# A change to a kernel

A Trainium2 kernel in raw Bass. Each change is traced through the code before it is run; then its result is given, and at the end why.

## The inputs

From the reference program:

~~~python
kernel_name = 'mk_xattn_ffn_d1_seqx_r8_7d802f'
~~~

The reference program's inputs, by name, type and shape:

~~~text
x: float32 [8, 56, 128]
ctx_768: float32 [8, 1500, 96]
L0_xattn_Wq: float32 [128, 512]
L0_xattn_Wk: float32 [96, 512]
L0_xattn_Wv: float32 [96, 512]
L0_xattn_Wout: float32 [512, 128]
L0_xattn_bout: float32 [128]
L0_ffn_clip_x: float32 [1]
L0_ffn_clip_down: float32 [1]
L0_ffn_w_gate: float32 [352, 128]
L0_ffn_w_up: float32 [352, 128]
L0_ffn_w_down: float32 [128, 352]
~~~

## The kernel

This version passes the check below. Parts that the changes do not touch are left out, as marked.

~~~python
import concourse.bass as bass
from concourse import mybir
from contextlib import ExitStack
F32 = mybir.dt.float32
F32R = mybir.dt.float32r
BF16 = mybir.dt.bfloat16
ACT = mybir.ActivationFunctionType
ALU = mybir.AluOpType
AX = mybir.AxisListType
B, S, D = 8, 56, 128
M, C = 1500, 96
H, DH = 8, 64
F = 352
KT = 125
T = M // KT
HQ = H * S
G = 4
GQ = HQ // G
MC = 500
NM = M // MC
CHUNKS = G * NM
PAIRS = B // 2
TOK = 2 * S
ALLTOK = B * S
LAG = 3
RING = 4
SCALE = DH ** -0.5
EPS = 1e-5
QMAX = 127.0
ROUND = 1.5 * 2.0 ** 23
FT = [(0, 128), (128, 128), (256, 96)]
def program(nc, x_d, ctxT_d, ctx_d, wqT_d, wkT_d, wvT_d, wout_d, bout_d, clipx_d, clipd_d,
            wg_d, wu_d, wd_d, out_d):
    stack = ExitStack()
    with stack:
        def sb(name, shape, dt=F32):
            return stack.enter_context(nc.sbuf_tensor(name, shape, dt))
        def ps(name, cols=512, dt=F32):
            return stack.enter_context(nc.psum_tensor(name, [128, cols], dt))
        def sem(name):
            return stack.enter_context(nc.semaphore(name))
        ident = sb("ident", [128, 128])
# ... lines 43 to 45 left out
        wqk = sb("wqk", [D, H, C])
        wvo = sb("wvo", [C, H, D])
        bout = sb("bout", [TOK, D])
        clips = sb("clips", [128, 2])
        sig127 = sb("sig127", [128, 2])
        x_in = sb("x_in", [TOK, PAIRS, D])
        xb = sb("xb", [TOK, PAIRS, D])
# ... lines 53 to 59 left out
        xnT = sb("xnT", [D, ALLTOK])
        x1_now = sb("x1_now", [TOK, D])
        x1 = sb("x1", [TOK, PAIRS, D])
        xh = sb("xh", [TOK, PAIRS, D])
        stats2, mv2 = sb("stats2", [TOK, 6]), sb("mv2", [TOK, 2])
        veps2, rstd2, nt2 = sb("veps2", [TOK, 1]), sb("rstd2", [TOK, 1]), sb("nt2", [TOK, 1])
        q_hi = sb("q_hi", [C, B, HQ], F32R)
        q_lo = sb("q_lo", [C, B, HQ], F32R)
        q_now = [sb(f"q_now{p}", [C + 1, HQ], F32R) for p in range(2)]
# ... lines 69 to 75 left out
        maxima = [sb(f"maxima{p}", [GQ, G]) for p in range(2)]
# ... lines 77 to 79 left out
        den_t = sb("den_t", [32, HQ])
        inv_t = sb("inv_t", [C, HQ // 32])
        inv = sb("inv", [C, HQ])
        attn = sb("attn", [C, H, 2, S])
# ... lines 84 to 92 left out
        wscale, winv = sb("wscale", [128, 7]), sb("winv", [128, 7])
        xmax = sb("xmax", [TOK, PAIRS])
        xmax1 = sb("xmax1", [TOK, 1])
        xs = sb("xs", [128, 3])
        xscale = sb("xscale", [128, 6])
# ... lines 98 to 102 left out
        hmax = sb("hmax", [128, 3])
# ... lines 104 to 109 left out
        p_s = [ps(f"p_s{i}") for i in range(2)]
        p_m = ps("p_m", NM * 512)
        p_o = [ps(f"p_o{i}") for i in range(2)]
        p_x = ps("p_x")
        p_mb = [p_m[:, 512 * i:512 * i + 512] for i in range(NM)]
        q_banks = [p_s[0], p_s[1], p_o[0], p_o[1]]
        g_banks = [p_s[0], p_s[1], p_x]
        u_banks = p_mb
        names = """x_loaded qk_loaded vo_loaded bias_loaded ffn_loaded ident_made consts_made
            ln_step pow_made xn_made xnT_made xnT_copied wqk_made wqk_copied wvo_made wvo_copied
            q_made q_hi_made q_lo_made ones_made q_copied
            ctxT_hi_made ctxT_lo_made ctx_hi_made ctx_lo_made
            max_scored chunk_max_made max_made scored exp_made lo_made pv_done norm_step attn_made
            projected x1_made ln2_step veps2_made pow2_made xh_made
            w_step w_step2 warm_made w_quantised wT_made wT_copied clip_exp clip_step
            xhT_made xhT_copied xmax_step xmax_spread x_quantised gate_made up_made silu_made h_step
            hmax_ready hmax_spread h_step2 q_full_made last_attn_made x1T_made x1T_copied h_quantised y_made y_step out_stored act_warm""".split()
        sems = {n: sem(n) for n in names}
        s = type("Sems", (), sems)
        ctxT_loaded = [sem(f"ctxT_loaded{p}") for p in range(2)]
        ctx_loaded = [sem(f"ctx_loaded{p}") for p in range(2)]
        max_moved = [sem(f"max_moved{p}") for p in range(2)]
        block = stack.enter_context(nc.Block())
        def batches(eng, batch):
            batch(0, 0, 0, True, False)
            with eng.Fori(1, PAIRS) as i:
                batch(2 * i - 1, 1, i - 1, False, False)
                batch(2 * i, 0, i, False, False)
            batch(B - 1, 1, PAIRS - 1, False, True)
        @block.sync
        def _(sp):
            def load_ctx(b, par, half):
                sp.dma_start(ctxT_in[par][:, :], ctxT_d[bass.ds(b, 1), :, :].rearrange("o c m -> (o c) m"))\
                    .then_inc(ctxT_loaded[par], 16)
                sp.dma_start(ctx_in[par][:, :, :].rearrange("k t c -> k (t c)"),
                             ctx_d[bass.ds(b, 1), :, :].rearrange("o k n -> (o k) n"))\
                    .then_inc(ctx_loaded[par], 16)
            def move_max(b, par):
                for g in range(G):
                    sp.wait_ge(s.max_made, G * b + g + 1)
                    sp.dma_start(q_now[par][C:C + 1, g * GQ:(g + 1) * GQ].bitcast(F32),
                                 maxima[par][:, g:g + 1]).then_inc(max_moved[par], 16)
            sp.dma_start(x_in[:, :, :], x_d).then_inc(s.x_loaded, 16)
            sp.dma_start(wqT[:, :, :], wqT_d).then_inc(s.qk_loaded, 16)
            load_ctx(0, 0, 0)
            sp.wait_ge(s.qk_loaded, 32)
            load_ctx(1, 1, 0)
            sp.dma_start(wg[:, 0:2, :], wg_d[0:256, :].rearrange("(t p) h -> p t h", p=128)).then_inc(s.ffn_loaded, 16)
            sp.dma_start(wg[0:96, 2, :], wg_d[256:F, :]).then_inc(s.ffn_loaded, 16)
            sp.dma_start(wu[:, 0:2, :], wu_d[0:256, :].rearrange("(t p) h -> p t h", p=128)).then_inc(s.ffn_loaded, 16)
            sp.dma_start(wu[0:96, 2, :], wu_d[256:F, :]).then_inc(s.ffn_loaded, 16)
            sp.dma_start(wd[:, :], wd_d).then_inc(s.ffn_loaded, 16)
            move_max(0, 0)
            def load_second_next(b, par, half):
                sp.wait_ge(s.ctxT_lo_made, b + 1)
                sp.wait_ge(s.ctx_lo_made, b + 1)
                load_ctx(b + 2, par, half)
            load_second_next(0, 0, 0)
            move_max(1, 1)
# ... lines 169 to 180 left out
        def _(pool):
            pool.memset(ident[:, :], 0.0).then_inc(s.ident_made, 1)
            pool.wait_ge(s.ident_made, 1)
            pool.memset(minus_half[:, :], -0.5).then_inc(s.consts_made, 1)
# ... lines 185 to 187 left out
            pool.wait_ge(s.ident_made, 2)
            pool.tensor_copy(ident16[:, :], ident[:, :]).then_inc(s.ident_made, 1)
            pool.wait_ge(s.ident_made, 3)
            pool.wait_ge(s.ln_step, 3)
# ... lines 192 to 198 left out
            for h in range(H):
                pool.wait_ge(s.q_full_made, h + 1)
                pool.tensor_tensor(q_lo[:, :, h * S:(h + 1) * S],
                                   e_full[0:C, h % RING, :].rearrange("p (b i) -> p b i", i=S),
                                   q_hi[:, :, h * S:(h + 1) * S], ALU.subtract).then_inc(s.q_lo_made, 1)
            def batch(b, par, half, first, last):
                for t in range(T):
                    n = T * b + t
                    k = t % RING
                    pool.wait_ge(s.exp_made, 2 * n + 2)
                    pool.tensor_tensor(e_lo[:, k, :], e_full[:, k, :], e_hi[:, k, :], ALU.subtract)\
                        .then_inc(s.lo_made, 1)
                    if not first and not last and par == 0 and t == 10:
                        pool.wait_ge(s.veps2_made, half)
                        pool.tensor_tensor(rstd2[:, :], veps2[:, :], minus_half[:, 0:1], ALU.pow)\
                            .then_inc(s.pow2_made, 1)
            batches(pool, batch)
            pool.wait_ge(s.veps2_made, PAIRS)
            pool.tensor_tensor(rstd2[:, :], veps2[:, :], minus_half[:, 0:1], ALU.pow).then_inc(s.pow2_made, 1)
        @block.scalar
        def _(act):
            act.wait_ge(s.warm_made, 1)
            act.activation(warm[:, :], warm[:, :], ACT.Exp).then_inc(s.act_warm, 1)
            act.dma_start(wkT[:, :, :], wkT_d).then_inc(s.qk_loaded, 16)
            act.dma_start(clips[:, 0:1], clipx_d).then_inc(s.bias_loaded, 16)
            act.dma_start(clips[:, 1:2], clipd_d).then_inc(s.bias_loaded, 16)
            act.dma_start(bout[:, :], bout_d).then_inc(s.bias_loaded, 16)
            act.dma_start(wvT[:, :, :], wvT_d).then_inc(s.vo_loaded, 16)
            act.dma_start(wout[:, :, :], wout_d).then_inc(s.vo_loaded, 16)
            act.wait_ge(s.bias_loaded, 48)
            act.activation(sig127[:, :], clips[:, :], ACT.Exp, scale=-1.0).then_inc(s.clip_exp, 1)
            for k in range(2):
                act.wait_ge(s.wqk_made, k + 1)
                act.activation(wqk[:, 4 * k:4 * k + 4, :],
                               p_mb[k][:, 0:4 * C].rearrange("p (h c) -> p h c", c=C), ACT.Copy)\
                    .then_inc(s.wqk_copied, 1)
            act.wait_ge(s.xnT_made, 1)
            act.activation(xnT[:, :], p_x[:, 0:ALLTOK], ACT.Copy).then_inc(s.xnT_copied, 1)
            for h in range(H):
                q_psum = q_banks[h % 4][0:C, 0:ALLTOK]
                act.wait_ge(s.q_made, h + 1)
                act.activation(q_hi[:, :, h * S:(h + 1) * S], q_psum.rearrange("p (b i) -> p b i", i=S), ACT.Copy)\
                    .then_inc(s.q_hi_made, 1)
                if h >= RING:
                    act.wait_ge(s.q_lo_made, h - RING + 1)
                act.activation(e_full[0:C, h % RING, :], q_psum, ACT.Copy).then_inc(s.q_full_made, 1)
                if h % 2:
                    act.wait_ge(s.q_hi_made, h + 1)
                    cols = slice((h - 1) * S, (h + 1) * S)
                    act.activation(q_now[0][0:C, cols], q_hi[:, 0, cols], ACT.Copy).then_inc(s.q_copied, 1)
            def copy_q(b, par):
                act.activation(q_now[par][0:C, :], q_hi[:, bass.ds(b, 1), :].rearrange("c o n -> c (o n)"),
                               ACT.Copy).then_inc(s.q_copied, 1)
            def split_ctx_hi(b, par, half, part):
                if part == 0:
                    act.wait_ge(ctx_loaded[par], 16 * half + 16)
                tiles = slice(part * 3, part * 3 + 3)
                act.activation(ctx_hi[par][:, tiles, 0:C], ctx_in[par][:, tiles, :], ACT.Copy)\
                    .then_inc(s.ctx_hi_made, 1)
            def batch(b, par, half, first, last):
                if not last:
                    copy_q(b + 1, 1 - par)
                for t in range(T):
                    n = T * b + t
                    k = t % RING
                    if first and t in (2, 6):
                        part = t // 4
                        act.wait_ge(s.wvo_made, part + 1)
                        act.activation(wvo[:, 4 * part:4 * part + 4, :],
                                       p_x[0:C, 0:4 * D].rearrange("p (h c) -> p h c", c=D), ACT.Copy)\
                            .then_inc(s.wvo_copied, 1)
                    if not last and t in (4, 6, 8, 10):
                        split_ctx_hi(b + 1, 1 - par, half + par, t // 2 - 2)
                    act.wait_ge(s.scored, n + 1)
                    if not (first and t < RING):
                        act.wait_ge(s.pv_done, n - RING + 1)
                    act.activation(e_hi[:, k, :], p_s[t % 2][0:KT, 0:HQ], ACT.Exp, scale=SCALE)\
                        .then_inc(s.exp_made, 1)
                    act.activation(e_full[:, k, :], p_s[t % 2][0:KT, 0:HQ], ACT.Exp, scale=SCALE)\
                        .then_inc(s.exp_made, 1)
            batches(act, batch)
            act.activation(warm[:, :], sig127[0:1, :], ACT.Silu).then_inc(s.act_warm, 1)
            act.wait_ge(s.xhT_made, 1)
            act.activation(xhT[:, :], p_s[1][:, 0:ALLTOK], ACT.Copy).then_inc(s.xhT_copied, 1)
            act.wait_ge(s.x1T_made, 1)
            act.activation(x1T[:, :], p_s[0][:, 0:ALLTOK], ACT.Copy).then_inc(s.x1T_copied, 1)
            act.wait_ge(s.xmax_step, 5)
            for f, (f0, fn) in enumerate(FT):
                act.wait_ge(s.gate_made, f + 1)
                act.activation(silu[0:fn, f, :], g_banks[f][0:fn, 0:ALLTOK], ACT.Silu,
                               scale=xscale[0:fn, f:f + 1]).then_inc(s.silu_made, 1)
        @block.vector
        def _(dve):
            dve.memset(warm[:, :], 0.0).then_inc(s.warm_made, 1)
            dve.memset(wmax[:, :], 1.0).then_inc(s.w_step, 1)
            dve.wait_ge(s.x_loaded, 16)
            for p in range(PAIRS):
# ... lines 296 to 301 left out
            dve.wait_ge(s.ln_step, 2)
            dve.tensor_scalar(veps[:, :], mv[:, :, 1], EPS, None, ALU.add).then_inc(s.ln_step, 1)
            dve.wait_ge(s.ln_step, 3)
            dve.wait_ge(s.pow_made, 1)
            newton(dve, rstd[:, :], nt[:, :], veps[:, :], s.ln_step, 3)
            for p in range(PAIRS):
                dve.tensor_scalar(xn[:, p, :], x_in[:, p, :], mv[:, p, 0:1], rstd[:, p:p + 1],
                                  ALU.subtract, ALU.mult).then_inc(s.xn_made, 1)
            def split_ctxT_hi(b, par, half, first=False):
                dve.wait_ge(ctxT_loaded[par], 16 * half + 16)
                if not first:
                    dve.wait_ge(s.scored, T * (b - 1))
                dve.tensor_copy(ctxT_hi[par][0:C, :], ctxT_in[par][:, :]).then_inc(s.ctxT_hi_made, 1)
            def split_ctxT_lo(b, par):
                dve.wait_ge(s.ctxT_hi_made, b + 1)
                dve.tensor_tensor(ctxT_lo[par][:, :], ctxT_in[par][:, :], ctxT_hi[par][0:C, :], ALU.subtract)\
                    .then_inc(s.ctxT_lo_made, 1)
            def split_ctx_lo(b, par):
                dve.wait_ge(s.ctx_hi_made, 4 * (b + 1))
                dve.tensor_tensor(ctx_lo[par][:, :, :], ctx_in[par][:, :, :], ctx_hi[par][:, :, 0:C],
                                  ALU.subtract).then_inc(s.ctx_lo_made, 1)
            def chunk(b, c):
                dve.wait_ge(s.max_scored, CHUNKS * b + c + 1)
                dve.reduce_max(chunk_max[:, c // NM, c % NM:c % NM + 1], p_mb[c % NM][0:GQ, 0:MC], AX.X)\
                    .then_inc(s.chunk_max_made, 1)
            def group(b, par, g):
                dve.wait_ge(s.chunk_max_made, CHUNKS * b + NM * g + NM)
                dve.reduce_max(maxima[par][:, g:g + 1], chunk_max[:, g, :], AX.X).then_inc(s.max_made, 1)
            split_ctxT_hi(0, 0, 0, True)
            for c in range(CHUNKS):
                chunk(0, c)
                if c >= NM and c % NM == 0:
                    group(0, 0, c // NM - 1)
            group(0, 0, G - 1)
            split_ctxT_lo(0, 0)
            dve.wait_ge(ctx_loaded[0], 16)
            dve.tensor_copy(ctx_hi[0][:, :, 0:C], ctx_in[0][:, :, :]).then_inc(s.ctx_hi_made, 4)
            split_ctx_lo(0, 0)
            def normalise(b, par, step):
                done = 5 * b
                if step == 0:
                    dve.wait_ge(s.pv_done, T * b + T)
                    dve.transpose(den_t[:, :], p_o[par][C:128, 0:HQ]).then_inc(s.norm_step, 1)
                elif step == 1:
                    dve.wait_ge(s.norm_step, done + 1)
                    dve.reciprocal(inv_t[0:32, :], den_t[:, :].rearrange("p (k j) -> p k j", j=32)[:, :, 0])\
                        .then_inc(s.norm_step, 1)
                elif step == 2:
                    dve.wait_ge(s.norm_step, done + 2)
                    dve.tensor_copy(inv_t[32:64, :], inv_t[0:32, :]).then_inc(s.norm_step, 1)
                    dve.tensor_copy(inv_t[64:96, :], inv_t[0:32, :]).then_inc(s.norm_step, 1)
                elif step == 3:
                    dve.wait_ge(s.norm_step, done + 4)
                    dve.transpose(inv[:, :], inv_t[:, :].unsqueeze(2).to_broadcast([C, HQ // 32, 32]))\
                        .then_inc(s.norm_step, 1)
                else:
                    dve.wait_ge(s.norm_step, done + 5)
                    dve.tensor_tensor(attn[:, :, par, :], p_o[par][0:C, 0:HQ].rearrange("p (h i) -> p h i", i=S),
                                      inv[:, :].rearrange("p (h i) -> p h i", i=S), ALU.mult)\
                        .then_inc(s.attn_made, 1)
            def normalise_last():
                base, par = 5 * (B - 1), 1
                dve.wait_ge(s.pv_done, T * B)
                for half in range(2):
                    cols = slice(half * (HQ // 2), (half + 1) * (HQ // 2))
                    blocks = slice(half * (HQ // 64), (half + 1) * (HQ // 64))
                    heads = slice(half * (H // 2), (half + 1) * (H // 2))
                    dve.transpose(den_t[:, cols], p_o[par][C:128, cols]).then_inc(s.norm_step, 1)
                    dve.wait_ge(s.norm_step, base + 1)
                    dve.reciprocal(inv_t[0:32, blocks],
                                   den_t[:, cols].rearrange("p (k j) -> p k j", j=32)[:, :, 0]).then_inc(s.norm_step, 1)
                    dve.wait_ge(s.norm_step, base + 2)
                    dve.tensor_copy(inv_t[32:64, blocks], inv_t[0:32, blocks]).then_inc(s.norm_step, 1)
                    dve.tensor_copy(inv_t[64:96, blocks], inv_t[0:32, blocks]).then_inc(s.norm_step, 1)
                    dve.wait_ge(s.norm_step, base + 4)
                    dve.transpose(inv[:, cols], inv_t[:, blocks].unsqueeze(2).to_broadcast([C, HQ // 64, 32]))\
                        .then_inc(s.norm_step, 1)
                    dve.wait_ge(s.norm_step, base + 5)
                    dve.tensor_tensor(attn[:, heads, par, :], p_o[par][0:C, cols].rearrange("p (h i) -> p h i", i=S),
                                      inv[:, cols].rearrange("p (h i) -> p h i", i=S), ALU.mult)\
                        .then_inc(s.last_attn_made, 1)
                    base += 5
            def residual(p, step):
                if step == 0:
                    dve.wait_ge(s.projected, p + 1)
                    dve.tensor_tensor(x1_now[:, :], p_x[0:TOK, 0:D],
                                      xb[:, bass.ds(p, 1), :].rearrange("t o n -> t (o n)"), ALU.add)\
                        .then_inc(s.x1_made, 1)
                elif step == 1:
                    dve.wait_ge(s.x1_made, p + 1)
                    dve.bn_stats(stats2[:, :], x1_now[:, :]).then_inc(s.ln2_step, 1)
                elif step == 2:
                    dve.wait_ge(s.ln2_step, 6 * p + 1)
                    dve.tensor_scalar(x1[:, bass.ds(p, 1), :].rearrange("t o n -> t (o n)"), x1_now[:, :],
                                      1.0, None, ALU.mult)
                    dve.bn_aggr(mv2[:, :], stats2[:, :]).then_inc(s.ln2_step, 1)
                else:
                    dve.wait_ge(s.ln2_step, 6 * p + 2)
                    dve.tensor_scalar(veps2[:, :], mv2[:, 1:2], EPS, None, ALU.add).then_inc(s.veps2_made, 1)
            def layernorm2(p):
                dve.wait_ge(s.pow2_made, p + 1)
                newton(dve, rstd2[:, :], nt2[:, :], veps2[:, :], s.ln2_step, 6 * p + 2)
                dve.tensor_scalar(xh[:, bass.ds(p, 1), :].rearrange("t o n -> t (o n)"), x1_now[:, :],
                                  mv2[:, 0:1], rstd2[:, :], ALU.subtract, ALU.mult).then_inc(s.xh_made, 1)
            dve.memset(hmax[:, :], 0.0).then_inc(s.attn_made, 1)
            dve.wait_ge(s.bias_loaded, 48)
            dve.tensor_tensor(xb[:, :, :], x_in[:, :, :],
                              bout[:, :].unsqueeze(1).to_broadcast([TOK, PAIRS, D]), ALU.add)
            dve.wait_ge(s.clip_exp, 1)
            dve.tensor_scalar(sig127[:, :], sig127[:, :], 1.0, QMAX, ALU.add, ALU.mult).then_inc(s.clip_step, 1)
            dve.wait_ge(s.clip_step, 1)
            dve.reciprocal(sig127[:, :], sig127[:, :]).then_inc(s.clip_step, 1)
            def quantise_weights():
                dve.wait_ge(s.ffn_loaded, 80)
                for k, w in ((0, wg), (3, wu)):
                    dve.reduce_max(wmax[:, k:k + 2], w[:, 0:2, :], AX.X, apply_absolute_value=True)
                    dve.reduce_max(wmax[0:96, k + 2:k + 3], w[0:96, 2, :], AX.X, apply_absolute_value=True)
                dve.reduce_max(wmax[:, 6:7], wd[:, :], AX.X, apply_absolute_value=True).then_inc(s.w_step, 1)
                dve.wait_ge(s.w_step, 2)
                dve.tensor_scalar(wscale[:, :], wmax[:, :], 1.0 / QMAX, None, ALU.mult).then_inc(s.w_step, 1)
                dve.wait_ge(s.w_step, 3)
                dve.reciprocal(winv[:, :], wscale[:, :]).then_inc(s.w_step, 1)
                dve.wait_ge(s.w_step, 4)
                jobs = [(w[0:fn, f, :], q[0:fn, f, :], winv[0:fn, k + f:k + f + 1], slice((k + f) * D, (k + f + 1) * D))
                        for k, w, q in ((0, wg, wg_q), (3, wu, wu_q)) for f, (_, fn) in enumerate(FT)]
                jobs += [(wd[:, :], wd_q[:, :], winv[:, 6:7], slice(6 * D, 6 * D + F))]
                for w, q, r, cols in jobs:
                    dve.tensor_scalar(wt1[0:w.shape[0], cols], w, r, ROUND, ALU.mult, ALU.add).then_inc(s.w_step, 1)
                for n, (w, q, r, cols) in enumerate(jobs):
                    fn = w.shape[0]
                    dve.wait_ge(s.w_step, 5 + n)
                    dve.tensor_scalar(wt2[0:fn, cols], wt1[0:fn, cols], ROUND, QMAX, ALU.subtract, ALU.min)\
                        .then_inc(s.w_step2, 1)
                for n, (w, q, r, cols) in enumerate(jobs):
                    dve.wait_ge(s.w_step2, 1 + n)
                    dve.tensor_scalar(q, wt2[0:w.shape[0], cols], -QMAX - 1, None, ALU.max)\
                        .then_inc(s.w_quantised, 1)
            def copy_weights():
                src = p_x[:, :].bitcast(BF16)
                for k, dst in enumerate((wgT[:, :], wuT[:, :], wdT[:, :, :])):
                    dve.wait_ge(s.wT_made, k + 1)
                    if k < 2:
                        dve.tensor_copy(dst, src[:, 0:F]).then_inc(s.wT_copied, 1)
                    else:
                        dve.tensor_copy(dst[:, 0:2, :], src[:, 0:2 * D].rearrange("p (f n) -> p f n", n=D))
                        dve.tensor_copy(dst[0:96, 2, :], src[0:96, 2 * D:3 * D]).then_inc(s.wT_copied, 1)
            def batch(b, par, half, first, last):
                nxt, nhalf = b + 1, half + par
                if last:
                    for step in range(5):
                        normalise(b - 1, 1 - par, step)
                    quantise_weights()
                    copy_weights()
                    return
                split_ctxT_hi(nxt, 1 - par, nhalf, first)
                for c in range(CHUNKS):
                    chunk(nxt, c)
                    if not first and 2 <= c <= 6:
                        normalise(b - 1, 1 - par, c - 2)
                    if not first and par == 0 and 8 <= c:
                        residual(half - 1, c - 8)
                    if c >= NM and c % NM == 0:
                        group(nxt, 1 - par, c // NM - 1)
                group(nxt, 1 - par, G - 1)
                split_ctxT_lo(nxt, 1 - par)
                if not first and par == 0:
                    layernorm2(half - 1)
                split_ctx_lo(nxt, 1 - par)
            batches(dve, batch)
            dve.reduce_max(xmax[:, 0:3], xh[:, 0:3, :], AX.X, apply_absolute_value=True)
            normalise_last()
            for step in range(4):
                residual(PAIRS - 1, step)
            layernorm2(PAIRS - 1)
            dve.wait_ge(s.xh_made, PAIRS)
            dve.reduce_max(xmax[:, 3:4], xh[:, 3, :], AX.X, apply_absolute_value=True).then_inc(s.xmax_step, 1)
            dve.wait_ge(s.xmax_step, 1)
            dve.reduce_max(xmax1[:, :], xmax[:, :], AX.X).then_inc(s.xmax_step, 1)
            dve.wait_ge(s.xmax_spread, 1)
            dve.reduce_max(xs[:, 0:1], p_mb[0][:, 0:TOK], AX.X).then_inc(s.xmax_step, 1)
            dve.wait_ge(s.xmax_step, 3)
            dve.tensor_scalar(xs[:, 1:2], xs[:, 0:1], sig127[:, 0:1], None, ALU.mult).then_inc(s.xmax_step, 1)
            dve.wait_ge(s.xmax_step, 4)
            dve.reciprocal(xs[:, 2:3], xs[:, 1:2])
            dve.tensor_scalar(xscale[:, :], wscale[:, 0:6], xs[:, 1:2], None, ALU.mult).then_inc(s.xmax_step, 1)
            dve.wait_ge(s.xmax_step, 5)
            dve.wait_ge(s.xhT_copied, 1)
            dve.tensor_scalar(xt1[:, :], xhT[:, :], xs[:, 2:3], ROUND, ALU.mult, ALU.add).then_inc(s.xmax_step, 1)
            dve.wait_ge(s.xmax_step, 6)
            dve.tensor_scalar(xt2[:, :], xt1[:, :], ROUND, QMAX, ALU.subtract, ALU.min).then_inc(s.xmax_step, 1)
            dve.wait_ge(s.xmax_step, 7)
            dve.tensor_scalar(xq[:, :], xt2[:, :], -QMAX - 1, None, ALU.max).then_inc(s.x_quantised, 1)
            for f, (_, fn) in enumerate(FT):
                dve.wait_ge(s.up_made, f + 1)
                dve.wait_ge(s.silu_made, f + 1)
                dve.scalar_tensor_tensor(hh[0:fn, f, :], u_banks[f][0:fn, 0:ALLTOK], xscale[0:fn, 3 + f:4 + f],
                                         silu[0:fn, f, :], ALU.mult, ALU.mult).then_inc(s.h_step, 1)
                dve.wait_ge(s.h_step, f + 1)
                last = dve.reduce_max(hmax[0:fn, f:f + 1], hh[0:fn, f, :], AX.X, apply_absolute_value=True)
            last.then_inc(s.h_step, 1)
            dve.wait_ge(s.h_step, 4)
            dve.reduce_max(hmax1[:, :], hmax[:, :], AX.X).then_inc(s.hmax_ready, 1)
            dve.wait_ge(s.hmax_spread, 1)
            dve.reduce_max(hs[:, 0:1], p_o[0][:, 0:128], AX.X).then_inc(s.h_step, 1)
            dve.wait_ge(s.h_step, 5)
            dve.tensor_scalar(hs[:, 1:2], hs[:, 0:1], sig127[:, 1:2], None, ALU.mult).then_inc(s.h_step, 1)
            dve.wait_ge(s.h_step, 6)
            dve.reciprocal(hs[:, 2:3], hs[:, 1:2]).then_inc(s.h_step, 1)
            dve.wait_ge(s.h_step, 7)
            for k, (fn, tiles) in enumerate(((128, slice(0, 2)), (96, slice(2, 3)))):
                dve.tensor_scalar(ht1[0:fn, tiles, :], hh[0:fn, tiles, :], hs[0:fn, 2:3], ROUND, ALU.mult, ALU.add)\
                    .then_inc(s.h_step, 1)
            dve.tensor_tensor(hs[:, 0:1], hs[:, 1:2], wscale[:, 6:7], ALU.mult).then_inc(s.y_step, 1)
            for k, (fn, tiles) in enumerate(((128, slice(0, 2)), (96, slice(2, 3)))):
# ... lines 516 to 527 left out
        def _(pe):
# ... lines 529 to 541 left out
            def max_chunk(b, par, c, first=False):
                g, k = c // NM, c % NM
                if c == 0:
                    pe.wait_ge(s.ctxT_hi_made, b + 1)
                if first or c == 0:
                    pe.wait_ge(s.q_copied, g + 1 if first else b + G)
                if not (first and c < NM):
                    pe.wait_ge(s.chunk_max_made, CHUNKS * b + c - NM + 1)
                pe.matmul(p_mb[k][0:GQ, 0:MC], q_now[par][0:C, g * GQ:(g + 1) * GQ],
                          ctxT_hi[par][0:C, k * MC:(k + 1) * MC], start=True, stop=True).then_inc(s.max_scored, 1)
# ... lines 552 to 564 left out
            def weighted(b, par, t, early=False):
                n = T * b + t
                k = t % RING
                if t == 0:
                    pe.wait_ge(s.ctx_lo_made, b + 1)
                    if not early:
                        pe.wait_ge(s.attn_made, b)
                pe.wait_ge(s.exp_made, 2 * n + 1)
                pe.matmul(p_o[par][:, 0:HQ], ctx_hi[par][:, t, :], e_hi[:, k, :], start=(t == 0), stop=False,
                          skip_group_check=True)
                pe.matmul(p_o[par][0:C, 0:HQ], ctx_lo[par][:, t, :], e_hi[:, k, :], start=False, stop=False,
                          skip_group_check=True)
                pe.wait_ge(s.lo_made, n + 1)
                pe.matmul(p_o[par][:, 0:HQ], ctx_hi[par][:, t, :], e_lo[:, k, :], start=False, stop=(t == T - 1),
                          skip_group_check=True).then_inc(s.pv_done, 1)
            def project(p, static=False):
                pe.wait_ge(s.attn_made, 2 * p + 3)
                for h in range(H):
                    last = pe.matmul(p_x[0:TOK, 0:D], attn[:, h, :, :].rearrange("c b i -> c (b i)"), wvo[:, h, :],
                                     start=(h == 0), stop=(h == H - 1))
                last.then_inc(s.projected, 1)
            def project_last(p):
                for h in range(H):
                    pe.wait_ge(s.last_attn_made, 1 + h // 4)
                    last = pe.matmul(p_x[0:TOK, 0:D], attn[:, h, :, :].rearrange("c b i -> c (b i)"), wvo[:, h, :],
                                     start=(h == 0), stop=(h == H - 1))
                last.then_inc(s.projected, 1)
            def weights_vo(k):
                if k == 0:
                    pe.wait_ge(s.vo_loaded, 32)
                else:
                    pe.wait_ge(s.wvo_copied, k)
                for j in range(4):
                    last = pe.matmul(p_x[0:C, j * D:(j + 1) * D], wvT[:, 4 * k + j, :], wout[:, 4 * k + j, :],
                                     start=True, stop=True)
                last.then_inc(s.wvo_made, 1)
            def transpose_weights(k):
                if k == 0:
                    pe.wait_ge(s.w_quantised, 7)
                else:
                    pe.wait_ge(s.wT_copied, k)
                o = p_x[:, :].bitcast(BF16)
                for f, (f0, fn) in enumerate(FT):
                    if k < 2:
                        last = pe.transpose(o[:, f0:f0 + fn], (wg_q, wu_q)[k][0:fn, f, :], ident16[0:fn, 0:fn])
                    else:
                        last = pe.transpose(o[0:fn, f * D:(f + 1) * D], wd_q[:, f0:f0 + fn], ident16[:, :])
                last.then_inc(s.wT_made, 1)
            def query(h):
                if h >= 4:
                    pe.wait_ge(s.q_full_made, h - 3)
                pe.matmul(q_banks[h % 4][0:C, 0:ALLTOK], wqk[:, h, :], xnT[:, :], start=True, stop=True)\
                    .then_inc(s.q_made, 1)
            for h in range(3):
                query(h)
            for g in range(G):
                for h in (2 * g + 3, 2 * g + 4):
                    if h < H:
                        query(h)
                for k in range(NM):
                    max_chunk(0, 0, NM * g + k, first=True)
            pe.wait_ge(s.q_lo_made, H)
            pe.wait_ge(s.ones_made, 4)
            def batch(b, par, half, first, last):
                for t in range(T):
                    scores(b, par, half, t, first)
                    if not last and 1 <= t <= 8:
                        for c in range(3 * t // 2 - 1, 3 * (t + 1) // 2 - 1):
                            max_chunk(b + 1, 1 - par, c)
                    if not first and par == 0 and t == 6:
                        project(half - 1)
                    if first and t in (1, 5):
                        weights_vo(t // 4)
                    if last and t in (9, 10, 11):
                        transpose_weights(t - 9)
                    if t >= LAG:
                        weighted(b, par, t - LAG, early=first)
                    elif not first:
                        weighted(b - 1, 1 - par, T - LAG + t)
            batch(0, 0, 0, True, False)
            with pe.Fori(1, PAIRS) as i:
                batch(2 * i - 1, 1, i - 1, False, False)
                batch(2 * i, 0, i, False, False)
            batch(B - 1, 1, PAIRS - 1, False, True)
            for t in range(T - LAG, T):
                weighted(B - 1, 1, t)
            project_last(PAIRS - 1)
            for p in range(PAIRS):
                pe.wait_ge(s.xh_made, p + 1)
                last = pe.transpose(p_s[1][:, p * TOK:(p + 1) * TOK], xh[:, p, :], ident[0:TOK, 0:TOK])
            last.then_inc(s.xhT_made, 1)
            pe.wait_ge(s.xmax_step, 2)
            pe.matmul(p_mb[0][:, 0:TOK], xmax1[:, 0:1].to_broadcast([TOK, 128]), ident[0:TOK, 0:TOK],
                      start=True, stop=True).then_inc(s.xmax_spread, 1)
            for p in range(PAIRS):
                last = pe.transpose(p_s[0][:, p * TOK:(p + 1) * TOK], x1[:, p, :], ident[0:TOK, 0:TOK])
            last.then_inc(s.x1T_made, 1)
            pe.wait_ge(s.x1T_copied, 1)
            pe.wait_ge(s.x_quantised, 1)
            for f, (f0, fn) in enumerate(FT):
                pe.matmul(g_banks[f][0:fn, 0:ALLTOK], wgT[:, f0:f0 + fn], xq[:, :], start=True, stop=True)\
                    .then_inc(s.gate_made, 1)
                pe.matmul(u_banks[f][0:fn, 0:ALLTOK], wuT[:, f0:f0 + fn], xq[:, :], start=True, stop=True)\
                    .then_inc(s.up_made, 1)
            pe.wait_ge(s.hmax_ready, 1)
            pe.matmul(p_o[0][:, 0:128], hmax1[:, 0:1].to_broadcast([128, 128]), ident[:, :],
                      start=True, stop=True).then_inc(s.hmax_spread, 1)
            pe.wait_ge(s.h_quantised, 2)
            for f, (f0, fn) in enumerate(FT):
                last = pe.matmul(p_o[1][:, 0:ALLTOK], wdT[0:fn, f, :], hq[0:fn, f, :], start=(f == 0), stop=(f == 2))
            last.then_inc(s.y_made, 1)
def newton(dve, r, t, v, step, n):
    dve.tensor_tensor(t, r, r, ALU.mult).then_inc(step, 1)
    dve.wait_ge(step, n + 1)
    dve.tensor_tensor(t, t, v, ALU.mult).then_inc(step, 1)
    dve.wait_ge(step, n + 2)
    dve.tensor_scalar(t, t, -0.5, 1.5, ALU.mult, ALU.add).then_inc(step, 1)
    dve.wait_ge(step, n + 3)
    dve.tensor_tensor(r, r, t, ALU.mult).then_inc(step, 1)
    dve.wait_ge(step, n + 4)
def kernel(x, ctx_768, L0_xattn_Wq, L0_xattn_Wk, L0_xattn_Wv, L0_xattn_Wout, L0_xattn_bout,
# ... lines 686 to 706 left out
    args = [nc.dram_tensor(k, v.shape, mybir.dt.from_np(v.dtype), kind="ExternalInput").ap() for k, v in arrays.items()]
    out = nc.dram_tensor("out_d", (D, ALLTOK), F32, kind="ExternalOutput").ap()
# ... lines 709 to 713 left out
~~~

## The check

Each version is built for the chip and then run in the instruction-level simulator with its race detector on. The run must end, and the outputs must be finite and agree with the reference within bounds. A version can fail by a data race, a semaphore race, a deadlock, NaN or inf, wrong values, a read of memory that it has not written, or a refusal by the build. The simulator fills memory that was never written with NaN and refuses most reads of bytes that still belong to an earlier tile.

## Change 1, to the kernel above

~~~diff
--- before.py
+++ after.py
@@ -23,6 +23,7 @@
 TOK = 2 * S
 ALLTOK = B * S
 LAG = 3
+CTX_STEPS = (4, 6, 7, 9)
 RING = 4
 SCALE = DH ** -0.5
 EPS = 1e-5
@@ -121,8 +122,8 @@
             ctxT_hi_made ctxT_lo_made ctx_hi_made ctx_lo_made
             max_scored chunk_max_made max_made scored exp_made lo_made pv_done norm_step attn_made
             projected x1_made ln2_step veps2_made pow2_made xh_made
-            w_step w_step2 warm_made w_quantised wT_made wT_copied clip_exp clip_step
-            xhT_made xhT_copied xmax_step xmax_spread x_quantised gate_made up_made silu_made h_step
+            w_step w_step2 warm_made first_q_made row_made w_quantised wT_made wT_copied clip_exp clip_step
+            xhT_made xhT_copied xmax_step xmax3_step xscale_made xmax_spread x_quantised gate_made up_made silu_made h_step
             hmax_ready hmax_spread h_step2 q_full_made last_attn_made x1T_made x1T_copied h_quantised y_made y_step out_stored act_warm""".split()
         sems = {n: sem(n) for n in names}
         s = type("Sems", (), sems)
@@ -159,7 +160,6 @@
             sp.dma_start(wu[:, 0:2, :], wu_d[0:256, :].rearrange("(t p) h -> p t h", p=128)).then_inc(s.ffn_loaded, 16)
             sp.dma_start(wu[0:96, 2, :], wu_d[256:F, :]).then_inc(s.ffn_loaded, 16)
             sp.dma_start(wd[:, :], wd_d).then_inc(s.ffn_loaded, 16)
-            move_max(0, 0)
             def load_second_next(b, par, half):
                 sp.wait_ge(s.ctxT_lo_made, b + 1)
                 sp.wait_ge(s.ctx_lo_made, b + 1)
@@ -208,7 +208,7 @@
                     pool.wait_ge(s.exp_made, 2 * n + 2)
                     pool.tensor_tensor(e_lo[:, k, :], e_full[:, k, :], e_hi[:, k, :], ALU.subtract)\
                         .then_inc(s.lo_made, 1)
-                    if not first and not last and par == 0 and t == 10:
+                    if not first and not last and par == 0 and t == 8:
                         pool.wait_ge(s.veps2_made, half)
                         pool.tensor_tensor(rstd2[:, :], veps2[:, :], minus_half[:, 0:1], ALU.pow)\
                             .then_inc(s.pow2_made, 1)
@@ -234,6 +234,10 @@
                     .then_inc(s.wqk_copied, 1)
             act.wait_ge(s.xnT_made, 1)
             act.activation(xnT[:, :], p_x[:, 0:ALLTOK], ACT.Copy).then_inc(s.xnT_copied, 1)
+            for g in range(G):
+                act.wait_ge(s.first_q_made, g + 1)
+                act.activation(q_now[0][0:C, g * GQ:(g + 1) * GQ], q_banks[g][0:C, 0:GQ], ACT.Copy)\
+                    .then_inc(s.q_copied, 1)
             for h in range(H):
                 q_psum = q_banks[h % 4][0:C, 0:ALLTOK]
                 act.wait_ge(s.q_made, h + 1)
@@ -242,10 +246,8 @@
                 if h >= RING:
                     act.wait_ge(s.q_lo_made, h - RING + 1)
                 act.activation(e_full[0:C, h % RING, :], q_psum, ACT.Copy).then_inc(s.q_full_made, 1)
-                if h % 2:
-                    act.wait_ge(s.q_hi_made, h + 1)
-                    cols = slice((h - 1) * S, (h + 1) * S)
-                    act.activation(q_now[0][0:C, cols], q_hi[:, 0, cols], ACT.Copy).then_inc(s.q_copied, 1)
+            act.wait_ge(s.row_made, 1)
+            act.activation(q_now[0][C:C + 1, :], p_x[C:C + 1, 0:HQ], ACT.Copy).then_inc(max_moved[0], 16 * G)
             def copy_q(b, par):
                 act.activation(q_now[par][0:C, :], q_hi[:, bass.ds(b, 1), :].rearrange("c o n -> c (o n)"),
                                ACT.Copy).then_inc(s.q_copied, 1)
@@ -267,8 +269,8 @@
                         act.activation(wvo[:, 4 * part:4 * part + 4, :],
                                        p_x[0:C, 0:4 * D].rearrange("p (h c) -> p h c", c=D), ACT.Copy)\
                             .then_inc(s.wvo_copied, 1)
-                    if not last and t in (4, 6, 8, 10):
-                        split_ctx_hi(b + 1, 1 - par, half + par, t // 2 - 2)
+                    if not last and t in CTX_STEPS:
+                        split_ctx_hi(b + 1, 1 - par, half + par, CTX_STEPS.index(t))
                     act.wait_ge(s.scored, n + 1)
                     if not (first and t < RING):
                         act.wait_ge(s.pv_done, n - RING + 1)
@@ -282,7 +284,7 @@
             act.activation(xhT[:, :], p_s[1][:, 0:ALLTOK], ACT.Copy).then_inc(s.xhT_copied, 1)
             act.wait_ge(s.x1T_made, 1)
             act.activation(x1T[:, :], p_s[0][:, 0:ALLTOK], ACT.Copy).then_inc(s.x1T_copied, 1)
-            act.wait_ge(s.xmax_step, 5)
+            act.wait_ge(s.xscale_made, 1)
             for f, (f0, fn) in enumerate(FT):
                 act.wait_ge(s.gate_made, f + 1)
                 act.activation(silu[0:fn, f, :], g_banks[f][0:fn, 0:ALLTOK], ACT.Silu,
@@ -328,6 +330,14 @@
                 dve.wait_ge(s.chunk_max_made, CHUNKS * b + NM * g + NM)
                 dve.reduce_max(maxima[par][:, g:g + 1], chunk_max[:, g, :], AX.X).then_inc(s.max_made, 1)
             split_ctxT_hi(0, 0, 0, True)
+            dve.memset(hmax[:, :], 0.0).then_inc(s.attn_made, 1)
+            dve.wait_ge(s.bias_loaded, 48)
+            dve.tensor_tensor(xb[:, :, :], x_in[:, :, :],
+                              bout[:, :].unsqueeze(1).to_broadcast([TOK, PAIRS, D]), ALU.add)
+            dve.wait_ge(s.clip_exp, 1)
+            dve.tensor_scalar(sig127[:, :], sig127[:, :], 1.0, QMAX, ALU.add, ALU.mult).then_inc(s.clip_step, 1)
+            dve.wait_ge(s.clip_step, 1)
+            dve.reciprocal(sig127[:, :], sig127[:, :]).then_inc(s.clip_step, 1)
             for c in range(CHUNKS):
                 chunk(0, c)
                 if c >= NM and c % NM == 0:
@@ -360,27 +370,19 @@
                                       inv[:, :].rearrange("p (h i) -> p h i", i=S), ALU.mult)\
                         .then_inc(s.attn_made, 1)
             def normalise_last():
-                base, par = 5 * (B - 1), 1
-                dve.wait_ge(s.pv_done, T * B)
-                for half in range(2):
-                    cols = slice(half * (HQ // 2), (half + 1) * (HQ // 2))
-                    blocks = slice(half * (HQ // 64), (half + 1) * (HQ // 64))
-                    heads = slice(half * (H // 2), (half + 1) * (H // 2))
-                    dve.transpose(den_t[:, cols], p_o[par][C:128, cols]).then_inc(s.norm_step, 1)
-                    dve.wait_ge(s.norm_step, base + 1)
-                    dve.reciprocal(inv_t[0:32, blocks],
-                                   den_t[:, cols].rearrange("p (k j) -> p k j", j=32)[:, :, 0]).then_inc(s.norm_step, 1)
-                    dve.wait_ge(s.norm_step, base + 2)
-                    dve.tensor_copy(inv_t[32:64, blocks], inv_t[0:32, blocks]).then_inc(s.norm_step, 1)
-                    dve.tensor_copy(inv_t[64:96, blocks], inv_t[0:32, blocks]).then_inc(s.norm_step, 1)
-                    dve.wait_ge(s.norm_step, base + 4)
+                for step in range(3):
+                    normalise(B - 1, 1, step)
+                dve.wait_ge(s.norm_step, 5 * (B - 1) + 4)
+                halves = [(slice(k * (HQ // 2), (k + 1) * (HQ // 2)), slice(k * (HQ // 64), (k + 1) * (HQ // 64)),
+                           slice(k * (H // 2), (k + 1) * (H // 2))) for k in range(2)]
+                for cols, blocks, _ in halves:
                     dve.transpose(inv[:, cols], inv_t[:, blocks].unsqueeze(2).to_broadcast([C, HQ // 64, 32]))\
                         .then_inc(s.norm_step, 1)
-                    dve.wait_ge(s.norm_step, base + 5)
-                    dve.tensor_tensor(attn[:, heads, par, :], p_o[par][0:C, cols].rearrange("p (h i) -> p h i", i=S),
+                for k, (cols, _, heads) in enumerate(halves):
+                    dve.wait_ge(s.norm_step, 5 * B + k)
+                    dve.tensor_tensor(attn[:, heads, 1, :], p_o[1][0:C, cols].rearrange("p (h i) -> p h i", i=S),
                                       inv[:, cols].rearrange("p (h i) -> p h i", i=S), ALU.mult)\
                         .then_inc(s.last_attn_made, 1)
-                    base += 5
             def residual(p, step):
                 if step == 0:
                     dve.wait_ge(s.projected, p + 1)
@@ -403,14 +405,6 @@
                 newton(dve, rstd2[:, :], nt2[:, :], veps2[:, :], s.ln2_step, 6 * p + 2)
                 dve.tensor_scalar(xh[:, bass.ds(p, 1), :].rearrange("t o n -> t (o n)"), x1_now[:, :],
                                   mv2[:, 0:1], rstd2[:, :], ALU.subtract, ALU.mult).then_inc(s.xh_made, 1)
-            dve.memset(hmax[:, :], 0.0).then_inc(s.attn_made, 1)
-            dve.wait_ge(s.bias_loaded, 48)
-            dve.tensor_tensor(xb[:, :, :], x_in[:, :, :],
-                              bout[:, :].unsqueeze(1).to_broadcast([TOK, PAIRS, D]), ALU.add)
-            dve.wait_ge(s.clip_exp, 1)
-            dve.tensor_scalar(sig127[:, :], sig127[:, :], 1.0, QMAX, ALU.add, ALU.mult).then_inc(s.clip_step, 1)
-            dve.wait_ge(s.clip_step, 1)
-            dve.reciprocal(sig127[:, :], sig127[:, :]).then_inc(s.clip_step, 1)
             def quantise_weights():
                 dve.wait_ge(s.ffn_loaded, 80)
                 for k, w in ((0, wg), (3, wu)):
@@ -464,32 +458,37 @@
                         group(nxt, 1 - par, c // NM - 1)
                 group(nxt, 1 - par, G - 1)
                 split_ctxT_lo(nxt, 1 - par)
+                split_ctx_lo(nxt, 1 - par)
                 if not first and par == 0:
                     layernorm2(half - 1)
-                split_ctx_lo(nxt, 1 - par)
             batches(dve, batch)
-            dve.reduce_max(xmax[:, 0:3], xh[:, 0:3, :], AX.X, apply_absolute_value=True)
+            dve.reduce_max(xmax[:, 0:3], xh[:, 0:3, :], AX.X, apply_absolute_value=True).then_inc(s.xmax3_step, 1)
+            dve.wait_ge(s.xmax3_step, 1)
+            dve.reduce_max(xmax[:, 2:3], xmax[:, 0:3], AX.X).then_inc(s.xmax_step, 1)
             normalise_last()
             for step in range(4):
                 residual(PAIRS - 1, step)
-            layernorm2(PAIRS - 1)
-            dve.wait_ge(s.xh_made, PAIRS)
-            dve.reduce_max(xmax[:, 3:4], xh[:, 3, :], AX.X, apply_absolute_value=True).then_inc(s.xmax_step, 1)
-            dve.wait_ge(s.xmax_step, 1)
-            dve.reduce_max(xmax1[:, :], xmax[:, :], AX.X).then_inc(s.xmax_step, 1)
+            dve.wait_ge(s.ln2_step, 6 * PAIRS - 4)
+            dve.tensor_scalar(x1_now[:, :], x1_now[:, :], mv2[:, 0:1], None, ALU.subtract).then_inc(s.xmax_step, 1)
+            dve.wait_ge(s.xmax_step, 2)
+            dve.reduce_max(xmax1[:, :], x1_now[:, :], AX.X, apply_absolute_value=True).then_inc(s.xmax_step, 1)
+            dve.wait_ge(s.pow2_made, PAIRS)
+            newton(dve, rstd2[:, :], nt2[:, :], veps2[:, :], s.ln2_step, 6 * (PAIRS - 1) + 2)
+            dve.tensor_tensor(xmax[:, 3:4], xmax1[:, :], rstd2[:, :], ALU.mult).then_inc(s.xmax_step, 1)
+            dve.tensor_scalar(xh[:, PAIRS - 1, :], x1_now[:, :], rstd2[:, :], None, ALU.mult).then_inc(s.xh_made, 1)
             dve.wait_ge(s.xmax_spread, 1)
-            dve.reduce_max(xs[:, 0:1], p_mb[0][:, 0:TOK], AX.X).then_inc(s.xmax_step, 1)
-            dve.wait_ge(s.xmax_step, 3)
+            dve.reduce_max(xs[:, 0:1], p_mb[0][:, 0:2 * TOK], AX.X).then_inc(s.xmax_step, 1)
+            dve.wait_ge(s.xmax_step, 5)
             dve.tensor_scalar(xs[:, 1:2], xs[:, 0:1], sig127[:, 0:1], None, ALU.mult).then_inc(s.xmax_step, 1)
-            dve.wait_ge(s.xmax_step, 4)
-            dve.reciprocal(xs[:, 2:3], xs[:, 1:2])
-            dve.tensor_scalar(xscale[:, :], wscale[:, 0:6], xs[:, 1:2], None, ALU.mult).then_inc(s.xmax_step, 1)
-            dve.wait_ge(s.xmax_step, 5)
+            dve.wait_ge(s.xmax_step, 6)
+            dve.reciprocal(xs[:, 2:3], xs[:, 1:2]).then_inc(s.xmax_step, 1)
+            dve.tensor_scalar(xscale[:, :], wscale[:, 0:6], xs[:, 1:2], None, ALU.mult).then_inc(s.xscale_made, 1)
+            dve.wait_ge(s.xmax_step, 7)
             dve.wait_ge(s.xhT_copied, 1)
             dve.tensor_scalar(xt1[:, :], xhT[:, :], xs[:, 2:3], ROUND, ALU.mult, ALU.add).then_inc(s.xmax_step, 1)
-            dve.wait_ge(s.xmax_step, 6)
+            dve.wait_ge(s.xmax_step, 8)
             dve.tensor_scalar(xt2[:, :], xt1[:, :], ROUND, QMAX, ALU.subtract, ALU.min).then_inc(s.xmax_step, 1)
-            dve.wait_ge(s.xmax_step, 7)
+            dve.wait_ge(s.xmax_step, 9)
             dve.tensor_scalar(xq[:, :], xt2[:, :], -QMAX - 1, None, ALU.max).then_inc(s.x_quantised, 1)
             for f, (_, fn) in enumerate(FT):
                 dve.wait_ge(s.up_made, f + 1)
@@ -611,18 +610,26 @@
                         last = pe.transpose(o[0:fn, f * D:(f + 1) * D], wd_q[:, f0:f0 + fn], ident16[:, :])
                 last.then_inc(s.wT_made, 1)
             def query(h):
-                if h >= 4:
+                if h < 4:
+                    pe.wait_ge(s.q_copied, h + 1)
+                else:
                     pe.wait_ge(s.q_full_made, h - 3)
                 pe.matmul(q_banks[h % 4][0:C, 0:ALLTOK], wqk[:, h, :], xnT[:, :], start=True, stop=True)\
                     .then_inc(s.q_made, 1)
-            for h in range(3):
-                query(h)
+            for h in range(H):
+                last = pe.matmul(q_banks[h // 2][0:C, (h % 2) * S:(h % 2 + 1) * S], wqk[:, h, :], xnT[:, 0:S], start=True, stop=True)
+                if h % 2:
+                    last.then_inc(s.first_q_made, 1)
             for g in range(G):
-                for h in (2 * g + 3, 2 * g + 4):
-                    if h < H:
-                        query(h)
                 for k in range(NM):
                     max_chunk(0, 0, NM * g + k, first=True)
+                query(2 * g)
+                query(2 * g + 1)
+            pe.wait_ge(s.max_made, G)
+            for g in range(G):
+                last = pe.matmul(p_x[C:C + 1, g * GQ:(g + 1) * GQ], maxima[0][:, g:g + 1], ident[0:GQ, 0:GQ],
+                                 start=True, stop=True)
+            last.then_inc(s.row_made, 1)
             pe.wait_ge(s.q_lo_made, H)
             pe.wait_ge(s.ones_made, 4)
             def batch(b, par, half, first, last):
@@ -648,17 +655,22 @@
             batch(B - 1, 1, PAIRS - 1, False, True)
             for t in range(T - LAG, T):
                 weighted(B - 1, 1, t)
+            pe.wait_ge(s.xh_made, PAIRS - 1)
+            for p in range(PAIRS - 1):
+                pe.transpose(p_s[1][:, p * TOK:(p + 1) * TOK], xh[:, p, :], ident[0:TOK, 0:TOK])
+                pe.transpose(p_s[0][:, p * TOK:(p + 1) * TOK], x1[:, p, :], ident[0:TOK, 0:TOK])
+            pe.wait_ge(s.xmax_step, 1)
+            pe.matmul(p_mb[0][:, 0:TOK], xmax[:, 2:3].to_broadcast([TOK, 128]), ident[0:TOK, 0:TOK],
+                      start=True, stop=True)
             project_last(PAIRS - 1)
-            for p in range(PAIRS):
-                pe.wait_ge(s.xh_made, p + 1)
-                last = pe.transpose(p_s[1][:, p * TOK:(p + 1) * TOK], xh[:, p, :], ident[0:TOK, 0:TOK])
-            last.then_inc(s.xhT_made, 1)
-            pe.wait_ge(s.xmax_step, 2)
-            pe.matmul(p_mb[0][:, 0:TOK], xmax1[:, 0:1].to_broadcast([TOK, 128]), ident[0:TOK, 0:TOK],
+            pe.wait_ge(s.xmax_step, 4)
+            pe.matmul(p_mb[0][:, TOK:2 * TOK], xmax[:, 3:4].to_broadcast([TOK, 128]), ident[0:TOK, 0:TOK],
                       start=True, stop=True).then_inc(s.xmax_spread, 1)
-            for p in range(PAIRS):
-                last = pe.transpose(p_s[0][:, p * TOK:(p + 1) * TOK], x1[:, p, :], ident[0:TOK, 0:TOK])
-            last.then_inc(s.x1T_made, 1)
+            pe.wait_ge(s.xh_made, PAIRS)
+            pe.transpose(p_s[1][:, (PAIRS - 1) * TOK:PAIRS * TOK], xh[:, PAIRS - 1, :], ident[0:TOK, 0:TOK])\
+                .then_inc(s.xhT_made, 1)
+            pe.transpose(p_s[0][:, (PAIRS - 1) * TOK:PAIRS * TOK], x1[:, PAIRS - 1, :], ident[0:TOK, 0:TOK])\
+                .then_inc(s.x1T_made, 1)
             pe.wait_ge(s.x1T_copied, 1)
             pe.wait_ge(s.x_quantised, 1)
             for f, (f0, fn) in enumerate(FT):
~~~

### Trace

**Step 1. The hunks in order.**
- Constants: `CTX_STEPS = (4, 6, 7, 9)`. New semaphores are first_q_made, row_made, xmax3_step and xscale_made.
- SP: `move_max(0, 0)` goes.
- Pool: the pow wait moves from t == 10 to t == 8.
- ACT start: q_now[0] rows 0:96 now come from q_banks. The `if h % 2` block goes. Row 96 comes from p_x, with max_moved[0] += 64.
- ACT batches: split_ctx_hi at the new steps. ACT tail: waits xscale_made.
- DVE: the hmax, xb and sig127 block moves ahead of the chunks. normalise_last is rewritten. split_ctx_lo precedes layernorm2. The tail renumbers xmax_step.
- PE: eight small query matmuls, reordered queries, a row matmul to p_x[96:97], and a reordered tail with halves of p_mb[0].

**Step 2. Small queries and bank reuse.** For h = 0..7 the output is q_banks[h // 2], columns 0:56 or 56:112. The second matmul with `start=True` clears bits, not data, so both halves stand. first_q_made reaches 4. ACT waits g+1, copies 112 columns, and q_copied reaches 1..4. query(0..3) wait q_copied 1..4, so each bank has been read before it is overwritten. query(4) waits q_full_made 1, after ACT's last read of bank 0. The operands wqk and xnT were used by query(0) at this same point before; PE waits there lie in the omitted lines.

**Step 3. Is there a startup deadlock?** PE issues all eight small matmuls without waiting on q_copied. max_chunk c = 3 waits chunk_max_made 1. DVE now first waits bias_loaded 48 and clip_exp 1. ACT gives clip_exp before its wqk copies, from DMAs on its own queue, so nothing in that chain needs a chunk. ACT then waits q_made 1, which needs query(0), after chunks 0..2 that have no chunk_max wait. `pe.wait_ge(s.max_made, G)` needs only DVE and chunks 0..11. No cycle appears.

**Step 4. The row matmul.** lhsT is maxima[0][:, g:g+1], [112, 1]; rhs is ident [112, 112]; output is [1, 112] at partition 96, a legal column start. p_x was last read for xnT. Four groups fill 448 fp32 columns, 1792 bytes in one bank. ACT reads partition 96 after row_made 1. weights_vo writes p_x at t = 1, after scores(0), whose max_moved wait is not printed. Partitions 0:96 are in any case other quadrants. Rounding this row to F32R shifts every exponent of a query equally and cancels in the quotient.

**Step 5. Semaphore max_moved[0].** ACT adds 16*4 = 64, the total of the four removed DMAs, so later thresholds keep their numbers. The Trainium skill's DMA page asks for a dedicated semaphore that is 0 at its first DMA use; this one is 64 then. Whether the build enforces that cannot be read from the code. In value terms the counts hold.

**Step 6. Waits lost with the removed `if h % 2` block.** It held `act.wait_ge(s.q_hi_made, h + 1)`, last at h = 7 with value 8. Which later ACT read leaned on it? batch(0) begins with copy_q(1, 1), which reads `q_hi[:, bass.ds(b, 1), :]`, all 448 columns of batch 1, written by the eight q_hi activations on ACT.

What does ACT now observe before that read? At h = 7 it waits q_lo_made 4. Pool's fourth subtraction waited q_full_made 4, so q_hi through h = 3 is known complete. After h = 7 comes only `act.wait_ge(s.row_made, 1)`.

Does row_made imply more? PE reaches it after max_made 4 and after query(7), which waited q_full_made 4. DVE's max_made 4 rests on max_scored 12, which rests on q_copied 4. ACT gave that before the h loop. So no path from the q_hi writes of h = 4..7 leads into row_made. PE waits q_lo_made 8 only afterwards.

Between the h = 7 write and copy_q stand the e_full copy and the row copy, both on ACT, and no ACT wait on either completion. The queue is strict FIFO, but the skill's VectorE page says a same-engine read after write is not made safe by order alone, with a ScalarE case among those measured stale. It also says an intervening DVE op removed the staleness on hardware. That is timing, not a semaphore edge. The old code waited on q_hi_made before each such read, and the new tail adds xmax3_step for the same purpose. The read of q_hi columns for h = 4..7 has no ordering edge.

**Step 7. normalise_last.** Steps 0..2 take norm_step from 35 to 39. The wait is 5*7+4 = 39. The transposes give 40 and 41, and the multiplies wait 40 and 41. Seven blocks of 32 are 224 columns, four heads. Consistent.

**Step 8. DVE tail counts.** xmax_step: the maximum of three gives 1, subtract 2, reduce 3, product 4, xs 5, times sig 6, reciprocal 7, xt1 8, xt2 9. Every wait matches. ln2_step 6*4-4 = 20 equals 6*3+2. The newton waits complete xmax1 before its product. rstd2 > 0, so max|x-m|*rstd is the right maximum.

**Step 9. PE tail.** exp_made and lo_made waits in weighted(7, 11) show that p_s is free of ACT reads before the transposes. p_mb[0] columns 0:112 keep their data under the second `start=True`. xmax_step 1 and 4 guard the two operands. xhT_made and x1T_made follow their last transposes. u_banks[0] is written after x_quantised, past the DVE read.

**Step 10. Does the pow at t = 8 deadlock?** Pool does e_lo(8) and then waits veps2. DVE makes veps2 at c = 11, whose matmul PE issues at t = 8 after scores(8) and before weighted(5). PE's needs there end at lo_made for tile 4. No cycle. split_ctx_lo now waits only ACT's t = 9 part, before exp(9), and exp(8) needs pv through tile 4. It also closes.

**Step 11. Hoisted memset.** attn_made becomes 1 early. weighted(1) waits 1 and uses p_o[1], whose q reads ended before q_lo_made 8. It closes.

**Step 12. Weighing.** Counts, shapes and values hold. The one uncovered access is copy_q(1, 1) reading q_hi for heads 4..7 after ACT's own writes, the q_hi_made wait having been removed. It is unordered on every schedule, though the bytes would usually be right. The mixed use of max_moved[0] is a lesser doubt. The forecast is a data race reported at the first copy_q, unless the detector credits ScalarE's own order.

Verdict before the run: it fails with a data race (chance of passing: 27 in 100).

### Result

The version failed with a data race.

~~~text
RaceCondition: Single-core race (core 0)
READ(q_hi) without proper synchronization with prior op WRITE(q_hi) which is Activation instruction #24, but this READ is only synchronized with Activation instructions through #23.
Prior Instruction I-497 : ACT Activation wait:S[q_made]>=5 out=[dt.float32r@q_hi_set+224:[[3584, 96], [448, 8], [1, 56]]] in=[dt.float32@p_s0_set:[[512, 96], [1, 448]], 0, 1, 0] func=ActivationFunctionType.Copy  update:S[q_hi_made]++1
Current Instruction I-514 : ACT Activation out=[dt.float32r@q_now1_set:[[448, 96], [1, 448]]] in=[dt.float32r@q_hi_set+448:[[3584, 96], [1, 448]], 0, 1, 0] func=ActivationFunctionType.Copy  update:S[q_copied]++1
~~~

## Trying a fix

Step 6 found this. Instruction #24, I-497, is the head 4 write of `q_hi` (`q_made` >= 5). I-514 is `copy_q(1, 1)`, reading `q_hi` into `q_now1`. ACT's waits cover only through #23, the head 3 copy behind `q_lo_made` 4, since the change removed the `q_hi_made` wait.

~~~diff
--- before.py
+++ after.py
@@ -247,4 +247,5 @@
                     act.wait_ge(s.q_lo_made, h - RING + 1)
                 act.activation(e_full[0:C, h % RING, :], q_psum, ACT.Copy).then_inc(s.q_full_made, 1)
+            act.wait_ge(s.q_hi_made, H)
             act.wait_ge(s.row_made, 1)
             act.activation(q_now[0][C:C + 1, :], p_x[C:C + 1, 0:HQ], ACT.Copy).then_inc(max_moved[0], 16 * G)
~~~

The eight head writes bring `q_hi_made` to exactly 8, and the new wait for `H` follows all of them in ACT's stream, so every later `copy_q` is ordered, in the loop too. None of those writes depends on anything after the wait, so no deadlock can arise. What remains is a fault hidden so far: the mixed use of `max_moved[0]`, the row through `p_x`, or the renumbered tail. Their recounted thresholds and orders agree, which favours a pass. Chance of passing: 86 in 100.

The patched version passed the check.

The pass confirms that the restored count orders the read and that no second fault shows in the check; the patched version was not run on a chip. The patch cures the fault and keeps the rest of the change. The wait also holds back the row copy into `q_now[0]`, which does not read `q_hi`, so it could stand just after that copy. The mixed use of `max_moved[0]` passed only with the rest, untested alone.

## Why change 1 failed

The rule comes from the message: queue order on ScalarE does not order a read after that engine's own write; a wait that proves the write complete or an explicit drain is needed. The Trainium skill's VectorE page agrees that same-engine read after write needs a semaphore. Before the change `act.wait_ge(s.q_hi_made, h + 1)` under `if h % 2` gave it, reaching 8 at h = 7. That page also found one intervening DVE op enough, and two ScalarE activations follow even the h = 7 write, so harm on a chip is unclear.

The trace in hindsight. The forecast before the run was right. Step 6 decided it and holds: it named the read, the four heads and the lost wait. The pass of the patched version settles for the check the doubt of step 5, since it keeps `.then_inc(max_moved[0], 16 * G)`; for a chip it settles nothing. It likewise agrees with steps 3, 7, 8 and 10, on deadlock and counts, though no run tested those hunks alone. Steps 2 and 4 touched left-out waits in PE and `scores`, and said so.

To carry over. When a block holding a same-engine completion wait is removed, list every later access on that engine, read or write, that relied on its value, and trace each remaining wait back to the exact instruction of that engine it proves complete.
